# A change to a kernel

A Trainium2 kernel in raw Bass. Each change is traced through the code before it is run; then its result is given, and at the end why.

## The inputs

From the reference program:

~~~python
kernel_name = 'mk_seq_postln_d1_jaxref_r4_920df3'
_drawn_inputs = setup_inputs
def setup_inputs(seed: int=0):
    np.random.seed(seed)
    _w = jnp.asarray
    def _L0_attn_setup():
        import jax, jax.numpy as jnp
        import numpy as np
        B, T, C, H = (2, 512, 256, 16)
        HS = C // H
        def _rope_cos_sin(t, hs):
            pos = jnp.arange(t, dtype=jnp.float32)[:, None]
            i = jnp.arange(1, hs // 2 + 1, dtype=jnp.float32)[None]
            theta = 1.0 / 10000.0 ** (2.0 * (i - 1.0) / hs)
            ang = pos * theta
            return (jnp.cos(ang), jnp.sin(ang))
        def _apply_rope(u, cos, sin):
            u2 = u.reshape(*u.shape[:-1], HS // 2, 2)
            x0, x1 = (u2[..., 0], u2[..., 1])
            c = cos[None, None]
            s = sin[None, None]
            r0 = x0 * c - x1 * s
            r1 = x0 * s + x1 * c
            return jnp.stack([r0, r1], axis=-1).reshape(u.shape)
        key = jax.random.key(seed)
        ks = jax.random.split(key, 5)
        return {'x': jax.random.normal(ks[0], (B, T, C), dtype=jnp.float32), 'W_qkv': jax.random.normal(ks[1], (C, 3 * C), dtype=jnp.float32) * 0.02, 'b_qkv': jax.random.normal(ks[2], (3 * C,), dtype=jnp.float32) * 0.02, 'W_proj': jax.random.normal(ks[3], (C, C), dtype=jnp.float32) * 0.02, 'b_proj': jax.random.normal(ks[4], (C,), dtype=jnp.float32) * 0.02}
    _L0_attn_in = _L0_attn_setup()
    def _L0_ffn_setup():
        import jax, jax.numpy as jnp
        import numpy as np
        B, S, D = (4, 512, 256)
        E = 8
        DFF = 1024
        CAP_FACTOR = 1.25
        key = jax.random.key(seed)
        ks = jax.random.split(key, 4)
        std_gate = float(np.sqrt(0.1 / D))
        inputs = jax.random.normal(ks[0], (B, S, D), dtype=jnp.float32)
        gate_w = jax.random.normal(ks[1], (E, D), dtype=jnp.float32) * std_gate
        w1 = jax.random.normal(ks[2], (E, D, DFF), dtype=jnp.float32) * (1.0 / np.sqrt(D))
        b1 = jnp.zeros((E, DFF), dtype=jnp.float32)
        w2 = jax.random.normal(ks[3], (E, DFF, D), dtype=jnp.float32) * (1.0 / np.sqrt(DFF))
        b2 = jnp.zeros((E, D), dtype=jnp.float32)
        return {'inputs': inputs, 'gate_w': gate_w, 'w1': w1, 'b1': b1, 'w2': w2, 'b2': b2}
    _L0_ffn_in = _L0_ffn_setup()
    _d = {'L0_attn_x': _L0_attn_in['x'], 'L0_attn_W_qkv': _L0_attn_in['W_qkv'], 'L0_attn_b_qkv': _L0_attn_in['b_qkv'], 'L0_attn_W_proj': _L0_attn_in['W_proj'], 'L0_attn_b_proj': _L0_attn_in['b_proj'], 'L0_ffn_gate_w': _L0_ffn_in['gate_w'], 'L0_ffn_w1': _L0_ffn_in['w1'], 'L0_ffn_b1': _L0_ffn_in['b1'], 'L0_ffn_w2': _L0_ffn_in['w2'], 'L0_ffn_b2': _L0_ffn_in['b2']}
    _x0 = _d['L0_attn_x']
    _d['L0_attn_x'] = jax.random.normal(jax.random.fold_in(jax.random.key(seed), 1), (2, 2048, 256), dtype=_x0.dtype)
    del _x0
    return _d
def setup_inputs(seed=0):
    import zlib
    import numpy as np
    out = dict(_drawn_inputs(seed))
    spreads = {'L0_ffn_b1': (0.0, 0.569), 'L0_ffn_b2': (0.0, 0.406)}
    factors = {'L0_attn_W_qkv': 6.14, 'L0_attn_b_qkv': 4.281, 'L0_attn_W_proj': 3.342}
    for name, (base, spread) in spreads.items():
        noise = np.random.default_rng([zlib.crc32(name.encode()), seed]).standard_normal(out[name].shape)
        drawn = base * np.exp(spread * noise) if base else spread * noise
        out[name] = jnp.asarray(drawn.astype(out[name].dtype))
    for name, factor in factors.items():
        out[name] = (out[name] * factor).astype(out[name].dtype)
    return out
~~~

## The kernel

This version passes the check below. Parts that the changes do not touch are left out, as marked.

~~~python
import math
from contextlib import ExitStack
import numpy as np
import concourse.bass as bass
from concourse import mybir
F32 = mybir.dt.float32
BF16 = mybir.dt.bfloat16
I32 = mybir.dt.int32
U32 = mybir.dt.uint32
ALU = mybir.AluOpType
ACT = mybir.ActivationFunctionType
AX = mybir.AxisListType
P = 128
B, T, C, H = 2, 2048, 256, 16
HS = C // H
KT = C // P
E, DFF = 8, 1024
CAP = math.ceil(1.25 * B * T / E)
CHUNK = 512
NCH = T // CHUNK
TPC = CHUNK // P
# ... lines 22 to 32 left out
VW = 2 * HS
LOWEST = -3.0e38
def in_register(engine, value):
    return value if isinstance(value, int) else engine.to_reg(value)
def project_qkv(nc, x, wqk, wv, bqk, bv2, rope_cos, rope_sin, ident, no_rows, pieces_d, v_d, slots_d):
    with ExitStack() as ctx:
        def sb(name, shape, dt=F32):
            return ctx.enter_context(nc.sbuf_tensor(name, shape, dt))
        def ps(name, shape, dt=F32):
            return ctx.enter_context(nc.psum_tensor(name, shape, dt))
        def sem(name):
            return ctx.enter_context(nc.semaphore(name))
        wqk_s = sb("wqk_s", [P, KT, 2 * C])
        wv_s = sb("wv_s", [P, KT, C])
# ... lines 47 to 50 left out
        id_s = sb("p1_id", [P, P])
        xin = [sb(f"xin{i}", [P, TPC, C]) for i in range(2)]
        xT = [sb(f"xT{i}", [P, KT, CHUNK]) for i in range(2)]
# ... lines 54 to 61 left out
        psT = ps("psT", [P, KT, CHUNK])
        psP = ps("psP", [P, QKG, CHUNK])
        psV = ps("psV", [P, TPC, C])
# ... lines 65 to 90 left out
        def _(sp):
# ... lines 92 to 105 left out
            sp.dma_start(id_s[:], ident).then_inc(id_loaded, 16)
# ... lines 107 to 133 left out
        def _(pe):
            pe.wait_ge(id_loaded, 16)
            def turn(b, c):
                i, n = c % 2, NCH * b + c
                pe.wait_ge(x_loaded[i], 16 * (2 * b + c // 2 + 1))
                pe.wait_ge(xT_ready, 1 + KT * n)
                for kt in range(KT):
                    for t in range(TPC):
                        last = nc.tensor.transpose(psT[:, kt, t * P:(t + 1) * P],
                                                   xin[i][:, t, kt * P:(kt + 1) * P], id_s[:])
                last.then_inc(x_turned[i], 1)
            def project_qk(b, c):
                i, n = c % 2, NCH * b + c
                pe.wait_ge(xT_ready, 1 + KT * (n + 1))
                pe.wait_ge(raw_ready, 1 + QKG * n)
                for g in range(QKG):
                    for kt in range(KT):
                        last = nc.tensor.matmul(psP[:, g, :], wqk_s[:, kt, g * P:(g + 1) * P], xT[i][:, kt, :],
                                                start=(kt == 0), stop=(kt == KT - 1))
                    last.then_inc(qk_projected, 1)
            def project_v(b, c):
                i, n = c % 2, NCH * b + c
                pe.wait_ge(v_ready, 1 + 2 * n)
                for t in range(TPC):
                    for kt in range(KT):
                        last = nc.tensor.matmul(psV[:, t, :], xT[i][:, kt, t * P:(t + 1) * P], wv_s[:, kt, :],
                                                start=(kt == 0), stop=(kt == KT - 1))
                    if t % 2:
                        last.then_inc(v_projected, 1)
# ... lines 163 to 177 left out
        def _(act):
            def turn(b, c):
                i = c % 2
                act.wait_ge(x_turned[i], 1 + 2 * b + c // 2 + 1)
                for kt in range(KT):
                    nc.scalar.activation(xT[i][:, kt, :], psT[:, kt, :], ACT.Copy).then_inc(xT_ready, 1)
# ... lines 184 to 188 left out
            def cut_hi(b, c, g):
# ... lines 190 to 193 left out
                nc.scalar.activation(hi[i][:, g, :], raw[i][:, g, :], ACT.Copy).then_inc(hi_ready, 1)
            def cut_mid(b, c, g):
                i, n = c % 2, NCH * b + c
                act.wait_ge(rest_ready, QKG * n + g + 1)
                nc.scalar.activation(mid[i][:, g, :], rots[i][:, g, :], ACT.Copy).then_inc(mid_ready, 1)
# ... lines 199 to 218 left out
        def _(dve):
# ... lines 220 to 224 left out
            def rope(b, c, g):
# ... lines 226 to 234 left out
                nc.vector.tensor_tensor(rots[i][:, g, :], rot[i][:, g, :], sin_s[:, cols],
                                        ALU.mult).then_inc(rot_scaled, 1)
                dve.wait_ge(cos_scaled, done)
                dve.wait_ge(rot_scaled, done)
                nc.vector.tensor_tensor(raw[i][:, g, :], xcos[i][:, g, :], rots[i][:, g, :],
                                        ALU.add).then_inc(roped, 1)
# ... lines 241 to 246 left out
            with dve.Fori(0, B) as b:
                for c in range(NCH):
# ... lines 249 to 251 left out
                    for half in range(2):
                        dve.wait_ge(v_projected, 2 * (NCH * b + c) + half + 1)
                        tiles = slice(2 * half, 2 * half + 2)
                        nc.vector.tensor_tensor(vt[c % 2][:, tiles, :, 0:HS],
                                                psV[:, tiles, :].rearrange("p t (h d) -> p t h d", d=HS),
                                                bv_s[:].rearrange("p t (h d) -> p t h d", d=HS),
                                                ALU.add).then_inc(v_ready, 1)
# ... lines 259 to 261 left out
        def _(pool):
            def scale_cos(b, c, g):
# ... lines 264 to 267 left out
                nc.gpsimd.tensor_tensor(xcos[i][:, g, :], raw[i][:, g, :], cos_s[:, cols],
                                        ALU.mult).then_inc(cos_scaled, 1)
# ... lines 270 to 289 left out
MAXJOBS = [(i, t, j, min(CHUNK, (i + 1) * P - t * CHUNK), t == i // TPC)
# ... lines 291 to 295 left out
def max_plan():
    steps = range(FIRST_MAX, END_MAX)
    width = [CHUNK - STEPS[n][2] for n in steps]
    total, jobs = sum(width), [w for *_, w, _ in MAXJOBS]
    plan, m, seen = {}, 0, 0
    for n, w in zip(steps, width):
        seen += w
        start = m
        while m < NMAX and sum(jobs[:m + 1]) <= seen / total * sum(jobs) + 1e-6:
# ... lines 305 to 309 left out
def attention(nc, pieces_d, v_d, causal, ident16, o_d):
    with ExitStack() as ctx:
# ... lines 312 to 328 left out
        scores = [ctx.enter_context(nc.psum_tensor(f"scores{p}", [P, 2, CHUNK], F32)) for p in range(2)]
        ring = [ctx.enter_context(nc.psum_tensor(f"ring{i}", [P, CHUNK], F32)) for i in range(3)]
        out_p = ctx.enter_context(nc.psum_tensor("out_p", [P, CHUNK], F32))
# ... lines 332 to 351 left out
        def _(sp):
            for semaphore in primed:
                sp.sem_inc(semaphore, 1)
            def load_chunk(b, g, i, c):
                cols = slice(c * CHUNK, (c + 1) * CHUNK)
                for r, (qp, kp) in enumerate(TERMS):
                    rows = slice(r * HS, (r + 1) * HS)
                    for stack, side, piece in ((q_stack, 0, qp), (k_stack, 1, kp)):
                        sp.dma_start(stack[i][rows, :, cols],
# ... lines 361 to 405 left out
        def _(pe):
            def score_step(u, i, n, after=()):
                c, kb, off = STEPS[n]
                for p in range(2):
                    pe.wait_ge(exp_done[p], NSTEP * u + n)
                    for hh in range(2):
                        j = 2 * p + hh
                        last = nc.tensor.matmul(scores[p][:, hh, off:CHUNK],
# ... lines 414 to 416 left out
                    last.then_inc(scores_ready[p], 1)
                    if after:
                        after[p]()
            def pv_step(u, i, n):
# ... lines 421 to 427 left out
                for j in range(HPU):
                    last = nc.tensor.matmul(out_p[j * VW:(j + 1) * VW, off:CHUNK],
                                            v_s[i][:, kb, j * VW:(j + 1) * VW], probs[n % 2][:, j, off:CHUNK],
                                            start=(kb == 0), stop=(n == LAST[c]))
                last.then_inc(pv_done[n % 2], 1)
            def max_job(u, i, m):
                qt, t, j, w, _ = MAXJOBS[m]
                if not (isinstance(u, int) and u == 0 and m < 3):
# ... lines 436 to 483 left out
        def _(act):
# ... lines 485 to 492 left out
            def copy_o(u, c):
# ... lines 494 to 496 left out
                nc.scalar.activation(o_s[c % 2][:], out_p[:], ACT.Copy).then_inc(o_copied, 1)
# ... lines 498 to 511 left out
        def _(dve):
# ... lines 513 to 515 left out
            def read_max(u, m):
                qt, t, j, w, diag = MAXJOBS[m]
                out = part_max[:, qt, j, t:t + 1]
                if diag:
# ... lines 520 to 523 left out
                    if not (isinstance(u, int) and u == 0 and m < 4):
                        dve.wait_ge(ring_read, read)
                    nc.vector.tensor_tensor_reduce(out=scratch[:, j, 0:w], in0=ring[m % 3][:, 0:w],
                                                   in1=mask_s[:, CHUNK - w:CHUNK], scale=1.0, scalar=LOWEST,
                                                   op0=ALU.add, op1=ALU.max, accum_out=out).then_inc(ring_read, 1)
                else:
                    dve.wait_ge(ring_full, NRING * u + m + 1)
                    nc.vector.tensor_reduce(out, ring[m % 3][:, 0:w], axis=AX.X, op=ALU.max).then_inc(ring_read, 1)
            def fold_maxima(u):
                dve.wait_ge(ring_read, NRING * u + NMAX)
                nc.vector.tensor_reduce(row_max[:].rearrange("p j i -> p i j"), part_max[:], axis=AX.X,
                                        op=ALU.max).then_inc(fold, 1)
                dve.wait_ge(fold, N_FOLD * u + 1)
                nc.vector.tensor_scalar(max_pieces[:, :, 0, :], row_max[:], -1.0, None, ALU.mult).then_inc(fold, 1)
                dve.wait_ge(fold, N_FOLD * u + 2)
                nc.vector.scalar_tensor_tensor(max_rest[:], row_max[:], -1.0, max_pieces[:, :, 0, :],
                                               ALU.mult, ALU.subtract).then_inc(fold, 1)
# ... lines 541 to 559 left out
        def _(pool):
            for i in range(2):
                nc.gpsimd.memset(k_stack[i][SROWS:KROWS], 1.0).then_inc(ones_set, 1)
            with pool.Fori(0, UNITS) as u:
                for d, n in enumerate(DIAG):
# ... lines 565 to 570 left out
                    nc.gpsimd.affine_select(out=block_, in_=block_, compare_op=ALU.is_ge, fill=0.0, base=0,
                                            pattern=[[0, HPU], [1, P]], channel_multiplier=-1).then_inc(masked, 1)
RW = C + 4
PROB, TOKEN = C, C + 1
NOWHERE = 1.0e6
TILES = B * T // P
NBLK = CAP // P
FT = DFF // P
assert CAP == NBLK * P
def project_and_gate(nc, x, o_d, wproj, bproj, gate, ident, before, ones, prefer, slot_base, tok0, slots_d, out_d):
    with ExitStack() as ctx:
        def sb(name, shape, dt=F32):
            return ctx.enter_context(nc.sbuf_tensor(name, shape, dt))
        def ps(name, shape, dt=F32):
            return ctx.enter_context(nc.psum_tensor(name, shape, dt))
        def sem(name):
            return ctx.enter_context(nc.semaphore(name))
        wproj_s = sb("wproj_s", [P, KT, C])
        bproj_s = sb("bproj_s", [P, C])
        gate_s = sb("gate_s", [P, KT, E])
        id_s = sb("p3_id", [P, P])
        before_s = sb("before_s", [P, P], BF16)
        ones_s = sb("ones_s", [P, P], BF16)
        prefer_s = sb("prefer_s", [P, TPC, E])
        slot_base_s = sb("slot_base_s", [P, TPC, E])
        token_s = sb("token_s", [P, TPC])
        eps_s = sb("eps_s", [P, 1])
        primer = sb("p3_primer", [2, P])
        count_s = sb("count_s", [P, E])
        o_s = [sb(f"p3_o{i}", [P, NG, CHUNK]) for i in range(2)]
        x_s = [sb(f"p3_x{i}", [P, TPC, C]) for i in range(2)]
        xb = [sb(f"xb{i}", [P, TPC, C]) for i in range(2)]
        rden = [sb(f"rden{i}", [P, H]) for i in range(2)]
        y_s = [sb(f"y_s{i}", [P, H, HS]) for i in range(2)]
        yT = [sb(f"yT{i}", [P, KT, P]) for i in range(2)]
        res = [sb(f"res{i}", [P, TPC, C]) for i in range(2)]
        stats = [sb(f"stats{i}", [P, 6]) for i in range(2)]
        mv = [sb(f"mv{i}", [P, TPC, 2]) for i in range(2)]
        std = [sb(f"std{i}", [P, TPC]) for i in range(2)]
        rstd = [sb(f"rstd{i}", [P, TPC]) for i in range(2)]
        var1 = [sb(f"var1_{i}", [P, TPC]) for i in range(2)]
        var2 = [sb(f"var2_{i}", [P, TPC]) for i in range(2)]
        std2 = [sb(f"std2_{i}", [P, TPC]) for i in range(2)]
        rstd2 = [sb(f"rstd2_{i}", [P, TPC]) for i in range(2)]
        rows = [sb(f"rows{i}", [P, TPC, RW]) for i in range(2)]
        plain = [sb(f"plain{i}", [P, TPC, C]) for i in range(2)]
        x1T = sb("x1T", [P, KT, CHUNK])
        top = sb("top", [P, TPC])
        shifted = sb("shifted", [P, TPC, E])
        wanted = sb("wanted", [P, TPC, E])
        best = sb("best", [P, TPC])
        onehot = sb("onehot", [P, TPC, E], BF16)
        expd = sb("expd", [P, TPC, E])
        total = sb("total", [P, TPC])
        rank_all = sb("rank_all", [P, TPC, E])
        rank_own = sb("rank_own", [P, TPC, E])
        rank = sb("rank", [P, TPC])
        base_own = sb("base_own", [P, TPC, E])
        slot0 = sb("slot0", [P, TPC])
        dropped = sb("dropped", [P, TPC])
        slot1 = sb("slot1", [P, TPC])
        slot = [sb(f"slot_index{i}", [P, TPC], U32) for i in range(2)]
        psA = [ps(f"psA{i}", [P, CHUNK]) for i in range(2)]
        psB = ps("psB", [P, KT, P])
        psC = [ps(f"psC{i}", [P, CHUNK]) for i in range(2)]
        psD = ps("psD", [P, KT, CHUNK])
        psL = ps("psL", [P, CHUNK])
        logits = psL[:, 0:TPC * E].rearrange("p (t e) -> p t e", e=E)
        ranks = psL[:, 64:64 + TPC * E].rearrange("p (t e) -> p t e", e=E)
        counts = psL[:, 128:128 + E]
        w_loaded = sem("w3_loaded")
        set_up = sem("set_up")
        loaded = [sem(f"loaded{i}") for i in range(2)]
        o_turned = sem("o_turned")
        y_ready = sem("y_ready")
        y_turned = sem("y_turned")
        yT_ready = sem("yT_ready")
        projected = sem("projected")
        xb_ready = sem("xb_ready")
        res_ready = sem("res_ready")
        den_ready = sem("den_ready")
        stat_ready = sem("stat_ready")
        mv_ready = sem("mv_ready")
        std_ready = sem("std_ready")
        rstd_ready = sem("rstd_ready")
        var_step = sem("var_step")
        std2_ready = sem("std2_ready")
        rstd2_ready = sem("rstd2_ready")
        rows_ready = sem("rows_ready")
        plain_ready = sem("plain_ready")
        plain_stored = [sem(f"plain_stored{i}") for i in range(2)]
        x1_turned = sem("x1_turned")
        x1T_ready = sem("x1T_ready")
        logits_ready = sem("logits_ready")
        gate_step = sem("gate_step")
        shifted_ready = sem("shifted_ready")
        exp_ready = sem("exp_ready")
        onehot_ready = sem("onehot_ready")
        ranks_ready = sem("ranks_ready")
        slots_ready = sem("slots_ready")
# ... lines 671 to 686 stand in the diff
            def load_two_ahead(n, i):
                turned, summed = in_register(sp, TPC * (n + 1)), in_register(sp, n + 1)
                sp.wait_ge(w_loaded, 16 * (n_w - 1))
                sp.wait_ge(o_turned, turned)
                sp.wait_ge(xb_ready, summed)
                load(n + 2, i)
            def store(n, i):
                done = in_register(sp, 1 + TPC * (n + 1))
                sp.wait_ge(w_loaded, 16 * (n_w - 1))
# ... lines 696 to 701 stand in the diff
                for i in (1, 0):
                    n = 2 * k + 2 - i
                    load_two_ahead(n, i)
                    store(n - 1, 1 - i)
            load_two_ahead(NC3 - 3, 1)
            for n in range(NC3 - 4, NC3):
                store(n, n % 2)
            for i in range(2):
                sp.wait_ge(plain_stored[i], 1 + 16 * NC3 // 2)
        @block.tensor
        def _(pe):
            pe.wait_ge(w_loaded, 16 * (n_w - 1))
            def turn_o(n, i, h, t):
                if t == 0:
                    pe.wait_ge(loaded[i], 32 * (h + 1))
                pe.wait_ge(y_ready, 1 + TPC * n + t)
                for g in range(NG):
# ... lines 719 to 725 stand in the diff
                for kt in range(KT):
                    last = nc.tensor.transpose(psB[:, kt, :],
# ... lines 728 to 733 stand in the diff
                    last = nc.tensor.matmul(psC[t % 2][:, 0:C], yT[t % 2][:, kt, :], wproj_s[:, kt, :],
                                            start=(kt == 0), stop=(kt == KT - 1))
                last.then_inc(projected, 1)
            def turn_x1(n, i):
                pe.wait_ge(rows_ready, TPC * (n + 1))
                for kt in range(KT):
                    for t in range(TPC):
                        last = nc.tensor.transpose(psD[:, kt, t * P:(t + 1) * P],
                                                   rows[i][:, t, kt * P:(kt + 1) * P], id_s[:])
                last.then_inc(x1_turned, 1)
            def gate_logits(n):
                pe.wait_ge(x1T_ready, KT * (n + 1))
                pe.wait_ge(slots_ready, 1 + n)
                for t in range(TPC):
                    for kt in range(KT):
                        last = nc.tensor.matmul(logits[:, t, :], x1T[:, kt, t * P:(t + 1) * P], gate_s[:, kt, :],
                                                start=(kt == 0), stop=(kt == KT - 1))
                last.then_inc(logits_ready, 1)
            def rank_chunk(n):
                pe.wait_ge(onehot_ready, n + 1)
                nc.tensor.matmul(ranks[:], before_s[:], onehot[:], start=True, stop=False)
                for t in range(TPC - 1):
                    later = TPC - 1 - t
                    nc.tensor.matmul(ranks[:, t + 1:TPC, :], ones_s[:],
                                     onehot[:, t:t + 1, :].to_broadcast([P, later, E]),
                                     start=False, stop=(t == TPC - 2))
                for t in range(TPC):
                    last = nc.tensor.matmul(counts, ones_s[:], onehot[:, t, :], start=(t == 0), stop=(t == TPC - 1))
                last.then_inc(ranks_ready, 1)
# ... lines 763 to 782 stand in the diff
            both(NC3 - 1, 1, NC3 // 2 - 1)
            turn_x1(NC3 - 1, 1)
            gate_logits(NC3 - 1)
            rank_chunk(NC3 - 1)
        @block.scalar
        def _(act):
            act.wait_ge(w_loaded, 16 * (n_w - 1))
            act.wait_ge(set_up, 2)
            def copy_yT(n, t):
                act.wait_ge(y_turned, TPC * n + t + 1)
                nc.scalar.activation(yT[t % 2][:], psB[:], ACT.Copy).then_inc(yT_ready, 1)
            def deviations(n, i):
                act.wait_ge(mv_ready, TPC * (n + 1))
                nc.scalar.activation(std[i][:], mv[i][:, :, 1], ACT.Sqrt, bias=eps_s[:]).then_inc(std_ready, 1)
                act.wait_ge(var_step, 2 * (n + 1))
                nc.scalar.activation(std2[i][:], var2[i][:], ACT.Sqrt, bias=eps_s[:]).then_inc(std2_ready, 1)
            def copy_x1T(n):
                act.wait_ge(x1_turned, n + 1)
                for kt in range(KT):
                    nc.scalar.activation(x1T[:, kt, :], psD[:, kt, :], ACT.Copy).then_inc(x1T_ready, 1)
# ... lines 803 to 822 stand in the diff
            deviations(0, 0)
            with act.Fori(0, NC3 // 2 - 1) as k:
                both(2 * k + 1, 1, k)
# ... lines 826 to 832 stand in the diff
            nc.vector.memset(eps_s[:], EPS).then_inc(set_up, 1)
            nc.vector.memset(count_s[:], 0.0).then_inc(set_up, 1)
            for i in range(2):
                nc.vector.memset(rows[i][:, :, C:RW], 0.0).then_inc(set_up, 1)
            dve.wait_ge(set_up, 4)
            dve.wait_ge(w_loaded, 16 * (n_w - 1))
            def normalise(n, t):
                m = TPC * n + t
                heads = psA[t % 2][:].rearrange("p (h w) -> p h w", w=VW)
                dve.wait_ge(o_turned, m + 1)
                nc.vector.reciprocal(rden[t % 2][:], heads[:, :, HS]).then_inc(den_ready, 1)
                dve.wait_ge(den_ready, m + 1)
                nc.vector.tensor_tensor(y_s[t % 2][:], heads[:, :, 0:HS],
                                        rden[t % 2][:].unsqueeze(2).to_broadcast([P, H, HS]),
                                        ALU.mult).then_inc(y_ready, 1)
            def residual(n, i, t):
                m = TPC * n + t
                dve.wait_ge(projected, m + 1)
                if t == 0:
                    dve.wait_ge(xb_ready, n + 1)
                nc.vector.tensor_tensor(res[i][:, t, :], psC[t % 2][:, 0:C], xb[i][:, t, :],
                                        ALU.add).then_inc(res_ready, 1)
                dve.wait_ge(res_ready, 1 + m + 1)
                nc.vector.bn_stats(stats[t % 2][:], res[i][:, t, :]).then_inc(stat_ready, 1)
                done = in_register(dve, m + 1)
                dve.wait_ge(set_up, 4)
                dve.wait_ge(stat_ready, done)
                nc.vector.bn_aggr(mv[i][:, t, :], stats[t % 2][:]).then_inc(mv_ready, 1)
            def norm_chunk(n, i, h):
                dve.wait_ge(std_ready, n + 1)
                dve.wait_ge(mv_ready, TPC * (n + 1))
                nc.vector.reciprocal(rstd[i][:], std[i][:]).then_inc(rstd_ready, 1)
                dve.wait_ge(rstd_ready, n + 1)
                nc.vector.tensor_tensor(var1[i][:], mv[i][:, :, 1], rstd[i][:], ALU.mult).then_inc(var_step, 1)
                dve.wait_ge(var_step, 2 * n + 1)
                nc.vector.tensor_tensor(var2[i][:], var1[i][:], rstd[i][:], ALU.mult).then_inc(var_step, 1)
                dve.wait_ge(rows_sent[i], 16 + 16 * TPC * h)
                if not (isinstance(n, int) and n == 0):
                    dve.wait_ge(plain_ready, 1 + TPC * (n - 1))
                for t in range(TPC):
                    nc.vector.tensor_scalar(rows[i][:, t, 0:C], res[i][:, t, :], mv[i][:, t, 0:1],
                                            rstd[i][:, t:t + 1], ALU.subtract, ALU.mult).then_inc(rows_ready, 1)
# ... lines 875 to 930 stand in the diff
                both(2 * k + 1, 1, k)
                both(2 * k + 2, 0, k + 1)
            both(NC3 - 1, 1, NC3 // 2 - 1)
            norm_plain(NC3 - 1, 1)
            choose(NC3 - 1)
            place(NC3 - 1, 1)
        @block.gpsimd
        def _(pool):
            for i in range(2):
                nc.gpsimd.dma_start(primer[i:i + 1, :], ident[i:i + 1, :]).then_inc(rows_sent[i], 16)
            pool.wait_ge(w_loaded, 16 * (n_w - 1))
            def add_bias(n, i, h):
                pool.wait_ge(loaded[i], 32 * (h + 1))
                if not (isinstance(n, int) and n == 0):
                    pool.wait_ge(res_ready, 1 + TPC * (n - 1))
                nc.gpsimd.tensor_tensor(xb[i][:], x_s[i][:], bproj_s[:].unsqueeze(1).to_broadcast([P, TPC, C]),
                                        ALU.add).then_inc(xb_ready, 1)
            def send(n, i):
                done = in_register(pool, 1 + (n + 1))
                pool.wait_ge(w_loaded, 16 * (n_w - 1))
                pool.wait_ge(slots_ready, done)
                for t in range(TPC):
                    nc.gpsimd.indirect_dma_start(
                        slots_d, bass.IndirectOffsetOnAxis(ap=slot[i][:, t:t + 1], axis=0),
                        rows[i][:, t, :], None, bounds_check=E * CAP - 1, oob_is_err=False,
                    ).then_inc(rows_sent[i], 16)
            add_bias(0, 0, 0)
            add_bias(1, 1, 0)
            with pool.Fori(0, NC3 // 2 - 1) as k:
                add_bias(2 * k + 2, 0, k + 1)
                send(2 * k, 0)
                add_bias(2 * k + 3, 1, k + 1)
                send(2 * k + 1, 1)
            for n in (NC3 - 2, NC3 - 1):
                send(n, n % 2)
            for i in range(2):
                pool.wait_ge(rows_sent[i], 16 + 16 * TPC * NC3 // 2)
def experts(nc, slots_d, w1, b1, w2, b2, ident, out_d):
    with ExitStack() as ctx:
        def sb(name, shape, dt=F32):
            return ctx.enter_context(nc.sbuf_tensor(name, shape, dt))
        def ps(name, shape, dt=F32):
            return ctx.enter_context(nc.psum_tensor(name, shape, dt))
        def sem(name):
            return ctx.enter_context(nc.semaphore(name))
        id_s = sb("p4_id", [P, P])
        eps_s = sb("p4_eps", [P, 1])
        primer = sb("p4_primer", [2, P])
        w1_s = [sb(f"w1_s{i}", [P, KT, DFF]) for i in range(2)]
        w2_s = [sb(f"w2_s{i}", [P, FT, C]) for i in range(2)]
        b1_s = [sb(f"b1_s{i}", [P, FT]) for i in range(2)]
        b2_s = [sb(f"b2_s{i}", [P, C]) for i in range(2)]
        xe = [sb(f"xe{i}", [P, NBLK, RW]) for i in range(2)]
        token = [sb(f"token{i}", [P, NBLK], U32) for i in range(2)]
        xeT = [sb(f"xeT{i}", [P, NBLK * KT, P]) for i in range(2)]
        hT = sb("hT", [P, FT, CAP])
        eo = [sb(f"eo{i}", [P, C]) for i in range(2)]
        z = [sb(f"z{i}", [P, C]) for i in range(2)]
        stats = [sb(f"p4_stats{i}", [P, 6]) for i in range(2)]
# ... lines 990 to 993 left out
        psX = [ps(f"psX{i}", [P, CHUNK]) for i in range(2)]
        psH = [ps(f"psH{i}", [P, CHUNK]) for i in range(4)]
        psY = [ps(f"psY{i}", [P, CHUNK]) for i in range(2)]
        PARTS = [(0, 3), (3, NBLK)]
        PAIRS = [(blk, kt) for blk in range(NBLK) for kt in range(KT)]
# ... lines 999 to 1002 left out
        w_loaded = [sem(f"p4_w{i}") for i in range(2)]
# ... lines 1004 to 1020 left out
        def _(sp):
            def load_weights(e, i):
                for dst, src in ((w1_s, w1), (b1_s, b1), (w2_s, w2)):
                    sp.dma_start(dst[i][:], src[e]).then_inc(w_loaded[i], 16)
# ... lines 1025 to 1027 left out
            sp.dma_start(id_s[:], ident).then_inc(const_loaded, 16)
# ... lines 1029 to 1031 left out
            with sp.Fori(0, E // 2 - 1) as k:
# ... lines 1033 to 1039 left out
        def _(pe):
            def turn(e, i, uses):
                pe.wait_ge(xe_loaded[i], 32 * uses)
                for s, group in enumerate(TURNS):
                    if not (isinstance(e, int) and e == 0 and s < 2):
                        pe.wait_ge(xeT_ready, NT * e + s - 1)
                    for at, (blk, kt) in enumerate(group):
                        last = nc.tensor.transpose(psX[s % 2][:, at * P:(at + 1) * P],
                                                   xe[i][:, blk, kt * P:(kt + 1) * P], id_s[:])
                    last.then_inc(turned, 1)
            def up(e, i, uses):
                xv = xeT[i][:].rearrange("p (b k) q -> p b k q", k=KT)
                pe.wait_ge(w_loaded[i], 48 * uses)
                pe.wait_ge(xeT_ready, NT * (e + 1))
                for ft in range(FT):
# ... lines 1055 to 1058 left out
                    for part, (b0, b1_) in enumerate(PARTS):
                        for kt in range(KT):
                            last = nc.tensor.matmul(psH[2 * (ft % 2) + part][:, 0:(b1_ - b0) * P],
                                                    w1_s[i][:, kt, ft * P:(ft + 1) * P], xv[:, b0:b1_, kt, :],
                                                    start=(kt == 0), stop=(kt == KT - 1))
                        last.then_inc(h_ready, 1)
            def down(e, i):
                pe.wait_ge(relu_done, 2 * FT * (e + 1))
                for blk in range(NBLK):
                    n = NBLK * e + blk
                    if not (isinstance(e, int) and e == 0 and blk < 1):
                        pe.wait_ge(eo_ready, n - 1)
                    for ft in range(FT):
                        last = nc.tensor.matmul(psY[blk % 2][:, 0:C], hT[:, ft, blk * P:(blk + 1) * P],
                                                w2_s[i][:, ft, :], start=(ft == 0), stop=(ft == FT - 1))
                    last.then_inc(y_done, 1)
# ... lines 1075 to 1079 left out
            with pe.Fori(0, E // 2 - 1) as k:
# ... lines 1081 to 1085 left out
            up(E - 1, 1, E // 2)
            down(E - 1, 1)
        @block.scalar
        def _(act):
            def take_turn(e, i):
                for s, group in enumerate(TURNS):
                    act.wait_ge(turned, NT * e + s + 1)
                    nc.scalar.activation(xeT[i][:, 4 * s:4 * s + len(group), :].rearrange("p a q -> p (a q)"),
                                         psX[s % 2][:, 0:len(group) * P], ACT.Copy).then_inc(xeT_ready, 1)
# ... lines 1095 to 1110 left out
            with act.Fori(0, E // 2 - 1) as k:
# ... lines 1112 to 1116 left out
            relu(E - 1, 1)
            deviation(E - 1)
        @block.vector
        def _(dve):
            nc.vector.memset(eps_s[:], EPS).then_inc(eps_set, 1)
            def combine(e, i, blk, uses):
                n, h = NBLK * e + blk, blk % 2
                dve.wait_ge(y_done, n + 1)
                nc.vector.tensor_tensor(eo[h][:], psY[h][:, 0:C], b2_s[i][:], ALU.add).then_inc(eo_ready, 1)
                dve.wait_ge(eo_ready, n + 1)
                nc.vector.scalar_tensor_tensor(z[h][:], eo[h][:], xe[i][:, blk, PROB:PROB + 1],
                                               xe[i][:, blk, 0:C], ALU.mult, ALU.add).then_inc(z_ready, 1)
# ... lines 1129 to 1134 left out
            def norm(e, i, blk):
                n, h = NBLK * e + blk, blk % 2
                dve.wait_ge(std_ready, n + 1)
                nc.vector.reciprocal(rstd[h][:], std[h][:]).then_inc(rstd_ready, 1)
                dve.wait_ge(rstd_ready, n + 1)
                nc.vector.tensor_scalar(fin[i][:, blk, :], z[h][:], mv[h][:, 0:1], rstd[h][:, 0:1],
                                        ALU.subtract, ALU.mult).then_inc(fin_ready, 1)
            def expert(e, i, uses):
                dve.wait_ge(xe_loaded[i], 32 * uses)
                dve.wait_ge(sent[i], 16 + 16 * NBLK * (uses - 1))
                nc.vector.tensor_copy(token[i][:], xe[i][:, :, TOKEN]).then_inc(token_ready, 1)
# ... lines 1146 to 1152 left out
            with dve.Fori(0, E // 2) as k:
# ... lines 1154 to 1156 left out
        def _(pool):
            for i in range(2):
                nc.gpsimd.dma_start(primer[i:i + 1, :], ident[i:i + 1, :]).then_inc(sent[i], 16)
            with pool.Fori(0, E // 2) as k:
                for i in range(2):
                    e = 2 * k + i
                    pool.wait_ge(token_ready, e + 1)
                    for blk in range(NBLK):
# ... lines 1165 to 1167 left out
                        nc.gpsimd.indirect_dma_start(
                            out_d, bass.IndirectOffsetOnAxis(ap=token[i][:, blk:blk + 1], axis=0),
                            fin[i][:, blk, :], None, bounds_check=B * T - 1, oob_is_err=False,
                        ).then_inc(sent[i], 16)
            for i in range(2):
                pool.wait_ge(sent[i], 16 + 16 * NBLK * (E // 2))
def constants():
# ... lines 1175 to 1183 left out
    no_row[:, TOKEN] = NOWHERE
    eye = np.eye(P, dtype=np.float32)
    return {
# ... lines 1187 to 1190 left out
        "ident": eye,
        "ident16": eye.astype(bf),
        "before": (row[:, None] < row[None]).astype(bf),
        "ones16": np.ones((P, P), bf),
        "prefer": np.broadcast_to((E - np.arange(E)).astype(np.float32), (P, TPC, E)).copy(),
        "slot_base": np.broadcast_to((CAP * np.arange(E)).astype(np.float32), (P, TPC, E)).copy(),
        "tok0": (row[:, None] + P * np.arange(TPC)[None]).astype(np.float32),
    }
def program(nc, a, out, scratch):
    x = a["x"].rearrange("b (c t p) d -> b c p t d", t=TPC, p=P)
    pieces, v, o, slots = scratch
    project_qkv(nc, x, a["wqk"].rearrange("(k p) n -> p k n", p=P), a["wv"].rearrange("(k p) n -> p k n", p=P),
                a["bqk"], a["bv2"], a["rope_cos"], a["rope_sin"], a["ident"],
                a["no_row"].unsqueeze(1).to_broadcast([P, E * NBLK, RW]),
# ... lines 1205 to 1209 left out
    project_and_gate(nc, x.rearrange("b c p t d -> (b c) p t d"), o.rearrange("n g p q -> n p g q"),
                     a["wproj"].rearrange("(k p) n -> p k n", p=P), a["bproj"],
                     a["gate"].rearrange("(k p) e -> p k e", p=P), a["ident"], a["before"], a["ones16"],
                     a["prefer"], a["slot_base"], a["tok0"], slots,
                     out.rearrange("b (c t p) d -> (b c) p t d", t=TPC, p=P))
    experts(nc, slots.rearrange("(e n p) w -> e p n w", e=E, p=P), a["w1"].rearrange("e (k p) n -> e p k n", p=P),
            a["b1"], a["w2"].rearrange("e (f p) n -> e p f n", p=P),
            a["b2"], a["ident"], out.rearrange("b t d -> (b t) d"))
def kernel(L0_attn_x, L0_attn_W_qkv, L0_attn_b_qkv, L0_attn_W_proj, L0_attn_b_proj, L0_ffn_gate_w,
# ... lines 1219 to 1223 left out
    arrays = {
# ... lines 1225 to 1229 left out
        "wproj": np.asarray(L0_attn_W_proj),
        "bproj": np.broadcast_to(np.asarray(L0_attn_b_proj), (P, C)),
        "gate": np.asarray(L0_ffn_gate_w).T,
        "w1": np.asarray(L0_ffn_w1), "b1": np.asarray(L0_ffn_b1).reshape(E, FT, P).transpose(0, 2, 1), "w2": np.asarray(L0_ffn_w2),
        "b2": np.broadcast_to(np.asarray(L0_ffn_b2)[:, None, :], (E, P, C)),
# ... lines 1235 to 1240 left out
    scratch = [nc.dram_tensor(n, s, dt, kind="Internal").ap() for n, s, dt in (
        ("pieces_d", [B, NPIECE, 2 * C, T], BF16), ("v_d", [B, T, H * VW], F32),
        ("o_d", [B * NCH, NG, P, CHUNK], F32), ("slots_d", [E * CAP, RW], F32))]
    program(nc, a, out, scratch)
    return run_bass_kernel_spmd(nc, [arrays], core_ids=[0]).results[0]["out"]
~~~

## The check

Each version is built for the chip and then run in the instruction-level simulator with its race detector on. The run must end, and the outputs must be finite and agree with the reference within bounds. A version can fail by a data race, a semaphore race, a deadlock, NaN or inf, wrong values, a read of memory that it has not written, or a refusal by the build. The simulator fills memory that was never written with NaN and refuses most reads of bytes that still belong to an earlier tile.

## Change 1, to the kernel above

~~~diff
--- before.py
+++ after.py
@@ -671,16 +671,13 @@
         rows_sent = [sem(f"rows_sent{i}") for i in range(2)]
         NC3 = B * NCH
         n_w = 10
-        N_GATE = 16
+        N_GATE = 15
         primed = (plain_ready, *plain_stored, res_ready, slots_ready, yT_ready, y_ready)
         block = ctx.enter_context(nc.Block())
         @block.sync
         def _(sp):
             for semaphore in primed:
                 sp.sem_inc(semaphore, 1)
-            for dst, src in ((id_s, ident), (wproj_s, wproj), (bproj_s, bproj), (gate_s, gate), (before_s, before),
-                             (ones_s, ones), (prefer_s, prefer), (slot_base_s, slot_base), (token_s, tok0)):
-                sp.dma_start(dst[:], src).then_inc(w_loaded, 16)
             def load(n, i):
                 sp.dma_start(o_s[i][:], o_d[n]).then_inc(loaded[i], 16)
                 sp.dma_start(x_s[i][:], x[n]).then_inc(loaded[i], 16)
@@ -696,6 +693,9 @@
                 sp.wait_ge(plain_ready, done)
                 sp.dma_start(out_d[n], plain[i][:]).then_inc(plain_stored[i], 16)
             load(0, 0)
+            for dst, src in ((id_s, ident), (bproj_s, bproj), (wproj_s, wproj), (gate_s, gate), (before_s, before),
+                             (ones_s, ones), (prefer_s, prefer), (slot_base_s, slot_base), (token_s, tok0)):
+                sp.dma_start(dst[:], src).then_inc(w_loaded, 16)
             load(1, 1)
             load_two_ahead(0, 0)
             with sp.Fori(0, NC3 // 2 - 2) as k:
@@ -719,7 +719,7 @@
                     last = nc.tensor.transpose(psA[t % 2][:, g * P:(g + 1) * P], o_s[i][:, g, t * P:(t + 1) * P],
                                                id_s[:])
                 last.then_inc(o_turned, 1)
-            def project(n, t):
+            def turn_y(n, t):
                 m = TPC * n + t
                 pe.wait_ge(y_ready, 1 + m + 1)
                 pe.wait_ge(yT_ready, 1 + m)
@@ -728,6 +728,8 @@
                                                y_s[t % 2][:].rearrange("p h d -> p (h d)")[:, kt * P:(kt + 1) * P],
                                                id_s[:])
                 last.then_inc(y_turned, 1)
+            def project(n, t):
+                m = TPC * n + t
                 pe.wait_ge(yT_ready, 1 + m + 1)
                 pe.wait_ge(res_ready, 1 + m)
                 for kt in range(KT):
@@ -763,20 +765,27 @@
             def both(n, i, h):
                 turn_o(n, i, h, 0)
                 turn_o(n, i, h, 1)
-                project(n, 0)
+                turn_y(n, 0)
                 turn_x1(n - 1, 1 - i)
                 turn_o(n, i, h, 2)
+                turn_y(n, 1)
+                project(n, 0)
+                turn_o(n, i, h, 3)
+                turn_y(n, 2)
                 project(n, 1)
                 gate_logits(n - 1)
-                turn_o(n, i, h, 3)
+                turn_y(n, 3)
                 project(n, 2)
+                project(n, 3)
                 rank_chunk(n - 1)
-                project(n, 3)
             turn_o(0, 0, 0, 0)
             for t in range(TPC):
                 if t + 1 < TPC:
                     turn_o(0, 0, 0, t + 1)
-                project(0, t)
+                turn_y(0, t)
+                if t:
+                    project(0, t - 1)
+            project(0, TPC - 1)
             with pe.Fori(0, NC3 // 2 - 1) as k:
                 both(2 * k + 1, 1, k)
                 both(2 * k + 2, 0, k + 1)
@@ -803,20 +812,22 @@
             def exponentials(n):
                 act.wait_ge(shifted_ready, n + 1)
                 nc.scalar.activation(expd[:], shifted[:], ACT.Exp).then_inc(exp_ready, 1)
-            def plain_rows(n, i, h):
-                act.wait_ge(rstd2_ready, n + 1)
-                act.wait_ge(plain_stored[i], 1 + 16 * h)
-                for t in range(TPC):
+            def plain_rows(n, i, h, tiles):
+                if tiles[0] == 0:
+                    act.wait_ge(rstd2_ready, n + 1)
+                    act.wait_ge(plain_stored[i], 1 + 16 * h)
+                for t in tiles:
                     nc.scalar.activation(plain[i][:, t, :], rows[i][:, t, 0:C], ACT.Copy,
                                          scale=rstd2[i][:, t:t + 1]).then_inc(plain_ready, 1)
             def both(n, i, h_before):
                 copy_yT(n, 0)
                 copy_x1T(n - 1)
                 copy_yT(n, 1)
+                plain_rows(n - 1, 1 - i, h_before, (0, 1))
                 copy_yT(n, 2)
+                plain_rows(n - 1, 1 - i, h_before, (2, 3))
+                copy_yT(n, 3)
                 exponentials(n - 1)
-                copy_yT(n, 3)
-                plain_rows(n - 1, 1 - i, h_before)
                 deviations(n, i)
             for t in range(TPC):
                 copy_yT(0, t)
@@ -826,7 +837,7 @@
                 both(2 * k + 2, 0, k)
             both(NC3 - 1, 1, NC3 // 2 - 1)
             copy_x1T(NC3 - 1)
-            plain_rows(NC3 - 1, 1, NC3 // 2 - 1)
+            plain_rows(NC3 - 1, 1, NC3 // 2 - 1, range(TPC))
             exponentials(NC3 - 1)
         @block.vector
         def _(dve):
@@ -875,56 +886,66 @@
             def norm_plain(n, i):
                 dve.wait_ge(std2_ready, n + 1)
                 nc.vector.reciprocal(rstd2[i][:], std2[i][:]).then_inc(rstd2_ready, 1)
-            def then(n, step, instruction):
+            def step(n, k, instruction):
                 instruction.then_inc(gate_step, 1)
-                dve.wait_ge(gate_step, N_GATE * n + step)
+            def wait_step(n, k):
+                dve.wait_ge(gate_step, N_GATE * n + k)
             def per_tile(ap):
                 return ap.unsqueeze(2).to_broadcast([P, TPC, E])
             def choose(n):
                 dve.wait_ge(logits_ready, n + 1)
-                then(n, 1, nc.vector.tensor_reduce(top[:], logits, axis=AX.X, op=ALU.max))
+                step(n, 1, nc.vector.tensor_reduce(top[:], logits, axis=AX.X, op=ALU.max))
+                wait_step(n, 1)
                 nc.vector.tensor_tensor(shifted[:], logits, per_tile(top[:]), ALU.subtract).then_inc(shifted_ready, 1)
                 dve.wait_ge(shifted_ready, n + 1)
-                then(n, 2, nc.vector.scalar_tensor_tensor(wanted[:], shifted[:], 0.0, prefer_s[:],
+                step(n, 2, nc.vector.scalar_tensor_tensor(wanted[:], shifted[:], 0.0, prefer_s[:],
                                                           ALU.is_equal, ALU.mult))
-                then(n, 3, nc.vector.tensor_reduce(best[:], wanted[:], axis=AX.X, op=ALU.max))
+                wait_step(n, 2)
+                step(n, 3, nc.vector.tensor_reduce(best[:], wanted[:], axis=AX.X, op=ALU.max))
+                wait_step(n, 3)
                 nc.vector.tensor_tensor(onehot[:], wanted[:], per_tile(best[:]), ALU.is_equal).then_inc(onehot_ready, 1)
             def place(n, i):
+                dve.wait_ge(onehot_ready, n + 1)
+                step(n, 4, nc.vector.tensor_tensor(base_own[:], onehot[:], slot_base_s[:], ALU.mult))
                 dve.wait_ge(exp_ready, n + 1)
-                then(n, 4, nc.vector.tensor_reduce(total[:], expd[:], axis=AX.X, op=ALU.add))
-                then(n, 5, nc.vector.reciprocal(rows[i][:, :, PROB], total[:]))
-                then(n, 6, nc.vector.tensor_copy(rows[i][:, :, TOKEN], token_s[:]))
-                then(n, 7, nc.vector.tensor_scalar(token_s[:], token_s[:], float(CHUNK), None, ALU.add))
-                dve.wait_ge(onehot_ready, n + 1)
-                then(n, 8, nc.vector.tensor_tensor(base_own[:], onehot[:], slot_base_s[:], ALU.mult))
-                then(n, 9, nc.vector.tensor_reduce(slot0[:], base_own[:], axis=AX.X, op=ALU.add))
+                step(n, 5, nc.vector.tensor_reduce(total[:], expd[:], axis=AX.X, op=ALU.add))
+                wait_step(n, 4)
+                step(n, 6, nc.vector.tensor_reduce(slot0[:], base_own[:], axis=AX.X, op=ALU.add))
+                wait_step(n, 5)
+                step(n, 7, nc.vector.reciprocal(rows[i][:, :, PROB], total[:]))
                 dve.wait_ge(ranks_ready, n + 1)
-                then(n, 10, nc.vector.tensor_tensor(rank_all[:], ranks, count_s[:].unsqueeze(1).to_broadcast([P, TPC, E]),
-                                                    ALU.add))
-                then(n, 11, nc.vector.tensor_tensor(count_s[:], counts, count_s[:], ALU.add))
-                then(n, 12, nc.vector.tensor_tensor(rank_own[:], rank_all[:], onehot[:], ALU.mult))
-                then(n, 13, nc.vector.tensor_reduce(rank[:], rank_own[:], axis=AX.X, op=ALU.add))
-                then(n, 14, nc.vector.tensor_scalar(dropped[:], rank[:], float(CAP), NOWHERE, ALU.is_ge, ALU.mult))
-                then(n, 15, nc.vector.tensor_tensor(slot1[:], slot0[:], rank[:], ALU.add))
-                then(n, 16, nc.vector.tensor_tensor(slot1[:], slot1[:], dropped[:], ALU.add))
-                nc.vector.tensor_copy(slot[i][:], slot1[:]).then_inc(slots_ready, 1)
+                step(n, 8, nc.vector.tensor_tensor(rank_all[:], ranks, count_s[:].unsqueeze(1).to_broadcast([P, TPC, E]),
+                                                   ALU.add))
+                step(n, 9, nc.vector.tensor_copy(rows[i][:, :, TOKEN], token_s[:]))
+                wait_step(n, 8)
+                step(n, 10, nc.vector.tensor_tensor(rank_own[:], rank_all[:], onehot[:], ALU.mult))
+                step(n, 11, nc.vector.tensor_tensor(count_s[:], counts, count_s[:], ALU.add))
+                wait_step(n, 10)
+                step(n, 12, nc.vector.tensor_reduce(rank[:], rank_own[:], axis=AX.X, op=ALU.add))
+                wait_step(n, 12)
+                step(n, 13, nc.vector.tensor_scalar(dropped[:], rank[:], float(CAP), NOWHERE, ALU.is_ge, ALU.mult))
+                step(n, 14, nc.vector.tensor_tensor(slot1[:], slot0[:], rank[:], ALU.add))
+                step(n, 15, nc.vector.tensor_scalar(token_s[:], token_s[:], float(CHUNK), None, ALU.add))
+                wait_step(n, 15)
+                nc.vector.tensor_tensor(slot[i][:], slot1[:], dropped[:], ALU.add).then_inc(slots_ready, 1)
             def both(n, i, h):
                 normalise(n, 0)
                 norm_plain(n - 1, 1 - i)
                 normalise(n, 1)
+                normalise(n, 2)
                 residual(n, i, 0)
-                normalise(n, 2)
+                normalise(n, 3)
                 residual(n, i, 1)
                 choose(n - 1)
-                normalise(n, 3)
                 residual(n, i, 2)
                 residual(n, i, 3)
                 place(n - 1, 1 - i)
                 norm_chunk(n, i, h)
             normalise(0, 0)
+            normalise(0, 1)
             for t in range(TPC):
-                if t + 1 < TPC:
-                    normalise(0, t + 1)
+                if t + 2 < TPC:
+                    normalise(0, t + 2)
                 residual(0, 0, t)
             norm_chunk(0, 0, 0)
             with dve.Fori(0, NC3 // 2 - 1) as k:
~~~

### Trace

1. The hunks, in order.
- Hunk 1: `N_GATE` 16 to 15; the nine constant loads on `w_loaded` leave the head of the SP queue.
- Hunk 2: they return after `load(0, 0)`, with `bproj_s` before `wproj_s`.
- Hunks 3 and 4: `project` splits into `turn_y` (writes `psB`, increments `y_turned`) and `project` (writes `psC[t % 2]`, increments `projected`).
- Hunk 5: new TensorE order in `both` and in the prologue; touches `psA`, `psB`, `psC`, `psD`, `psL`.
- Hunks 6 and 7: `plain_rows` takes tile lists and moves earlier on ScalarE; `exponentials` moves after `copy_yT(n, 3)`.
- Hunk 8: `then` splits into `step` and `wait_step` on `gate_step`; `place` is reordered; the last add writes `slot[i]` (U32) directly; `normalise` runs earlier.

2. Constant loads. Nine DMAs give 144 = `16 * (n_w - 1)`, and every consumer waits for the full 144. `load(0, 0)` increments `loaded[0]`, a different semaphore. The count is unchanged.

3. Can the prologue deadlock? With m = 4n + t, TensorE runs O0, O1, Y0, O2, Y1, P0, O3, Y2, P1, Y3, P2, P3. VectorE runs N0, N1, N2, R0, N3, R1, R2, R3. `turn_o` waits `y_ready >= 1 + m`, `turn_y` waits `y_ready >= m + 2` and `yT_ready >= 1 + m`, `project` waits `yT_ready >= m + 2` and `res_ready >= 1 + m`.
O0 passes on the prime, N0 gives `y_ready` 2, O1, then Y0. O2 needs 3 (N1). Y1 needs 3 and copy 0. N2 needs O2. P0 needs copy 0; R0 follows. O3 needs 4 (N2), Y2 needs 4 and copy 1. P1 needs `res_ready` 2 (R0). N3 follows O3. Y3 needs N3 and copy 2. P2 needs R1, P3 needs R2. Every wait is reachable.

4. Can the loop body deadlock? For n = 1: X0 (`turn_x1`) needs `rows_ready >= 4`, from `norm_chunk(0)` in the prologue. ScalarE runs C0, `copy_x1T(0)`, C1, plain (0,1), C2, plain (2,3), C3, Exp, `deviations`. Plain needs `rstd2_ready >= 1` from `norm_plain(0)`, which sits after N0 and needs `std2_ready` from `deviations(0, 0)`. G (`gate_logits(0)`) needs `x1T_ready >= 2` and the primed `slots_ready`. `choose(0)` follows R1 and needs G, which follows P1; P1 needs only R0. Y3 comes after G and needs N3 and C2, neither behind `choose`. Exp follows C3 and needs `shifted_ready` from `choose`. P3 needs C3 and R2. `rank_chunk` follows P3 and needs `onehot_ready`. `place` needs Exp and `ranks_ready`; `deviations(1)` needs R3, then `var_step` from `norm_chunk`, after `place`. No cycle; n = 4 and n = 7 have the same shape, and the tail chain X7, copy, G7, `choose(7)`, rank, `place(7)` is linear.

5. `y_s[t % 2]` overwritten early? N(m) writes the buffer that Y(m-2) read. N(m) waits `o_turned >= m + 1`. O2 is issued after Y0, O3 after Y1, the next O0 and O1 after Y2 and Y3. The Trainium skill, "TensorE: Matmul & The Clock Gate", states that matmuls start and end in program order and that an increment on the last one covers the earlier ones; transposes are matmuls. The wait closes it. `psA[t % 2]` against N(m-2): `y_ready >= 1 + m` even covers N(m-1).

6. `yT[t % 2]` and `psB`. Copy m writes `yT[m % 2]`, read by P(m-2), and waits `y_turned >= m + 1`. Y2 follows P0, Y3 follows P1, the next Y0 and Y1 follow P2 and P3, so the reader is finished. Y(m) overwrites the single `psB` only after `yT_ready >= 1 + m`, which is copy m-1. P(m) reads `yT[m % 2]` while copy m+1 writes the other buffer. `psC[t % 2]` is guarded by `res_ready >= 1 + m`.

7. `psL` is one bank holding logits, ranks and counts. `rank_chunk(n)` waits `onehot_ready`, raised after `shifted_ready` was waited, so the logit reads are done. G(n+1) waits `slots_ready >= n + 2`. The final add follows `wait_step(n, 15)`, so steps 8 and 11, which read ranks and counts, are complete before the bank is written again. `psD`: X(n+1) follows G(n), which waited `x1T_ready` for both copies. `x1T` is rewritten after `x1_turned`, later than G(n).

8. `gate_step` count. `choose` gives 3, `place` gives steps 4 to 15 in issue order: 15 per chunk. For n = 1, `wait_step(1, 1)` waits 16, the first increment after 15; for n = 7 the last wait is 120. All increments come from one engine's instructions, and labels equal issue positions.

9. Same-engine hazards in `place`. The Trainium skill, "VectorE: DVE Perf Modes", warns that a read after a write on VectorE needs a semaphore.
- Step 6 reads `base_own` (4): `wait_step(4)`. Step 7 reads `total` (5): `wait_step(5)`.
- Step 10 reads `rank_all` (8): `wait_step(8)`. Step 11 overwrites `count_s`, read by 8: the same wait.
- Step 12 reads `rank_own`: `wait_step(10)`. Steps 13 and 14 read `rank`: `wait_step(12)`, which also covers `slot0` (6).
- Step 15 overwrites `token_s`, read by 9: covered by the wait at 10. It is in place with exact overlap.
- The last add reads `slot1` and `dropped`: `wait_step(15)`.
- Next chunk's step 8 and 9 read `count_s` and `token_s` after the wait at 15.
No pair is open.

10. Cross-chunk scratch. `shifted` is rewritten by `choose(n)` after `place(n-1)` waited `exp_ready`. `expd` is rewritten after `shifted_ready >= n + 1`, later than step 5 of n-1. `onehot` is rewritten after `ranks_ready` and the wait at 15. `slot1` and `dropped` of n-1 are read by the unwaited last add; G(n) waits `slots_ready`, and `choose(n)` waits G(n). `slot[i]` and the PROB and TOKEN columns against `send(n-2)`: `norm_chunk(n)` waited `rows_sent[i]` earlier on VectorE.

11. The add into U32. Inputs are F32 in SBUF; the engine computes in fp32 and converts on write, as the removed copy did. Values are whole numbers up to about 1.0e6 + 4480 + 4096, below 2^24. Whether the build restricts the output dtype of `tensor_tensor`, the Trainium skill does not say; this stays a risk.

12. Moved `plain_rows`. It reads `rows[i][:, t, 0:C]`. Chain: ScalarE waits `rstd2_ready`, raised by `norm_plain`, which has no wait on `rows_ready`. It sits behind `copy_x1T(n - 1)` on ScalarE, which waits `x1_turned`, and X waited `rows_ready >= 4n`. In the tail `copy_x1T(7)` also precedes it. `plain[i]` is guarded by `plain_stored[i]`; tiles (2,3) follow the waits of (0,1). `plain_ready` still gains 4 per chunk, so `store` and `norm_chunk(n)` (`1 + 4(n-1)`, chunk n-2) hold. Earlier plain rows could let `store(n-1)` run sooner, with its own wait intact. PROB and TOKEN columns are disjoint from 0:C.

13. Weighing. No deadlock, race or miscount was found. The riskiest new accesses are the early write of `y_s` in `normalise(n, 2)`, closed by `dve.wait_ge(o_turned, m + 1)` with Y0 ahead of O2, and the U32 output, which could draw a build refusal. The version is expected to pass.

Verdict before the run: it passes the check (chance of passing: 82 in 100).

### Result

The version passed the check.

## Why change 1 passed

A near version failed with a data race:

~~~text
PsumBankConflict: PSUM bank conflict (core 0): PE WRITE(psB) and the earlier Activation READ(psB) both use PSUM bank 2, partitions 0-31, and nothing orders them: the earlier instruction is Activation instruction #785 and engine PE is only synchronized with Activation instructions through #784.
Prior Instruction I-8593 : ACT Activation wait:S[y_turned]>=1 out=[dt.float32@yT0_set:[[256, 128], [1, 256]]] in=[dt.float32@psB_set:[[512, 128], [1, 256]], 0, 1, 0] func=ActivationFunctionType.Copy  update:S[yT_ready]++1
[cut]
~~~

From that version to this one:

~~~diff
--- before.py
+++ after.py
@@ -632,5 +632,5 @@
         slot = [sb(f"slot_index{i}", [P, TPC], U32) for i in range(2)]
         psA = [ps(f"psA{i}", [P, CHUNK]) for i in range(2)]
-        psB = ps("psB", [P, 2, KT, P])
+        psB = ps("psB", [P, KT, P])
         psC = [ps(f"psC{i}", [P, CHUNK]) for i in range(2)]
         psD = ps("psD", [P, KT, CHUNK])
@@ -723,8 +723,7 @@
                 m = TPC * n + t
                 pe.wait_ge(y_ready, 1 + m + 1)
-                if not (isinstance(m, int) and m == 0):
-                    pe.wait_ge(yT_ready, 1 + m - 1)
+                pe.wait_ge(yT_ready, 1 + m)
                 for kt in range(KT):
-                    last = nc.tensor.transpose(psB[:, t % 2, kt, :],
+                    last = nc.tensor.transpose(psB[:, kt, :],
                                                y_s[t % 2][:].rearrange("p h d -> p (h d)")[:, kt * P:(kt + 1) * P],
                                                id_s[:])
@@ -801,5 +800,5 @@
             def copy_yT(n, t):
                 act.wait_ge(y_turned, TPC * n + t + 1)
-                nc.scalar.activation(yT[t % 2][:], psB[:, t % 2], ACT.Copy).then_inc(yT_ready, 1)
+                nc.scalar.activation(yT[t % 2][:], psB[:], ACT.Copy).then_inc(yT_ready, 1)
             def deviations(n, i):
                 act.wait_ge(mv_ready, TPC * (n + 1))
~~~

The change splits `project` into `turn_y` and `project`, so `turn_y(n, 1)` now runs before `project(n, 0)`. The wait on the copy inside `project` no longer stands between two transposes into `psB`. `psB` is `[P, KT, P]` fp32, 1 KiB per partition, a single buffer in one bank. The line that keeps it right is `pe.wait_ge(yT_ready, 1 + m)` in `turn_y`: with the prime of 1, it is met only after copies 0 to m-1 have finished, so the transpose of tile m never meets a ScalarE read of `psB`.

The near version made `psB` `[P, 2, KT, P]`, wrote `psB[:, t % 2, kt, :]` and waited for `1 + m - 1`. That shape is 2 × 2 × 128 × 4 = 2048 bytes, so both halves share one bank. For m = 1 the wait is 1, which the prime alone meets. The message names the earlier access, I-8593, the copy into `yT0` behind `y_turned >= 1`, which is copy 0; the PE write is cut from the message and is likely `turn_y(0, 1)`.

The rule comes from the message and from the Trainium skill, "PSUM — Partial Sum Buffer": two engines on one bank and quadrant collide even at disjoint columns. The simulator pass settles nothing about the chip (not run).

The trace in hindsight. Step 6 decided it: the single `psB` is overwritten only after copy m-1. It argued from shared bytes and did not name the bank rule. Step 9 says step 15's overwrite of `token_s`, read by 9, is "covered by the wait at 10"; recounted it holds, since `wait_step(n, 10)` needs ten increments, 9 included. One clause of step 4 is false: P1 does not need only R0, since `project` also waits `yT_ready >= 1 + m + 1`, which is copy 1. That copy is not behind `choose`, so the step's finding of no cycle stands. The result settles step 11's doubt: the build accepts the add into the U32 `slot[i]`. Step 4 took `rstd2_ready` and `deviations(0, 0)` from printed lines; `EPS` and `NG` are left out but decide nothing.

To carry over. When TensorE work is reordered or a PSUM tensor is split into halves for double buffering, compute its bytes per partition against the 2 KiB bank. If both halves share a bank, check that each write waits for the latest read of either half.
